# A change to a kernel

A Trainium2 kernel in Tile for eight cores. Each change is traced through the code before it is run; then its result is given, and at the end why.

## The inputs

From the reference program:

~~~python
kernel_name = 'mk_prb_d1_jaxref_r4_d312bd'
~~~

The reference program's inputs, by name, type and shape, before any split over the cores:

~~~text
L0_attn_x: bfloat16 [8, 1024, 256]
L0_attn_Wq: bfloat16 [256, 256]
L0_attn_Wk: bfloat16 [256, 256]
L0_attn_Wv: bfloat16 [256, 256]
L0_attn_Wo: bfloat16 [256, 256]
L0_ffn_col_emb: bfloat16 [16, 256]
L0_ffn_gate_w1: bfloat16 [256, 128]
L0_ffn_gate_b1: bfloat16 [128]
L0_ffn_gate_w2: bfloat16 [128, 16]
L0_ffn_gate_b2: bfloat16 [16]
L0_ffn_W_cols: bfloat16 [16, 256, 64]
L0_ffn_b_cols: bfloat16 [16, 64]
L0_ffn_proj_w: bfloat16 [1024, 256]
L0_ffn_proj_b: bfloat16 [256]
L0_ffn_ln_g: bfloat16 [256]
L0_ffn_ln_b: bfloat16 [256]
~~~

## The kernel

This version passes the check below.

~~~python
import numpy as np
import concourse.bass as bass
from concourse import mybir
from concourse.libnrt import (
    PhysicalAddress,
    get_dma_mask_from_physical,
    logical_to_physical_core_id,
)
BF = mybir.dt.bfloat16
F32 = mybir.dt.float32
F16 = mybir.dt.float16
AF = mybir.ActivationFunctionType
OP = mybir.AluOpType
AX = mybir.AxisListType
ET = mybir.EngineType
SHIFT = 40.0
SUM_LO = 1e-32
SUM_HI = 1e35
def input_shard_spec():
    return {"L0_attn_x": (("core_a", "core_b", "hbm"), None, None)}
def _rope_tables():
    inv = 1.0 / 10000.0 ** (np.arange(0, 16, 2, dtype=np.float64) / 16)
    ang = np.outer(np.arange(1024, dtype=np.float64), inv)
    full = np.concatenate([ang, ang], axis=1).T
    full = np.tile(full, (8, 1))
    return np.stack([np.cos(full), np.sin(full)], axis=1).astype(np.float16)
def _ident_rot():
    import ml_dtypes
    m = np.zeros((128, 256), np.float32)
    m[:, :128] = np.eye(128)
    for p in range(128):
        i = p % 16
        if i < 8:
            m[p + 8, 128 + p] = -1.0
        else:
            m[p - 8, 128 + p] = 1.0
    return m.astype(ml_dtypes.bfloat16)
def _masks():
    m = np.zeros((128, 10), np.float32)
    for p in range(128):
        m[p, (p // 16) % 2] = 1.0
        m[p, 2 + p // 16] = 1.0
    return m
def _steps():
    steps = []
    for g in range(2):
        for m in range(2):
            for kb in range(6):
                steps.append(("A", 2 * g + m, [(0, g, m, 1, kb, max(4, kb), 8 - max(4, kb))]))
            steps.append(("A", 2 * g + m, [(0, g, m, 1, 6, 6, 2), (256, g, m, 1, 7, 7, 1)]))
    for g in range(2):
        for m in range(2):
            steps.append(("B", 4 + g, [(0, g, m, 1, 0, 2, 2), (256, g, m, 1, 1, 2, 2)]))
            steps.append(("B", 4 + g, [(0, g, m, 1, 2, 2, 2), (256, g, m, 1, 3, 3, 1)]))
    steps.append(("D", 6, [(0, 0, 0, 2, 0, 0, 1), (256, 1, 0, 2, 0, 0, 1)]))
    for g in range(2):
        steps.append(("C", 7 + g, [(0, g, 0, 2, 0, 1, 1), (256, g, 0, 2, 1, 1, 1)]))
    return steps
def kernel(tc, ins, outs):
    nc = tc.nc
    out = outs[0]
    I = {k[3:]: v for k, v in ins.items()}
    x = I["attn_x"]
    cs_d = nc.inline_tensor(_rope_tables())
    ir_d = nc.inline_tensor(_ident_rot())
    mk_d = nc.inline_tensor(_masks())
    with (
        tc.sbuf_pool(name="cst", bufs=1) as P1,
        tc.sbuf_pool(name="wk", bufs=3) as P2,
        tc.sbuf_pool(name="pp", bufs=6) as PP,
        tc.psum_pool(name="big", bufs=3) as PB,
        tc.psum_pool(name="av", bufs=1) as PA,
        tc.psum_pool(name="misc", bufs=1) as PM,
    ):
        def sb(shape, dt, name):
            return P1.tile(shape, dt, name=name)
        xs = sb([128, 8, 256], BF, "xs")
        xv = x[0].rearrange("(t p) d -> p t d", p=128)
        ir = sb([128, 256], BF, "ir")
        W = {n: sb([128, 2, 256], BF, n) for n in ("Wq", "Wk", "Wv", "Wo")}
        Wc = sb([128, 2, 16, 64], BF, "Wc")
        wcv = I["ffn_W_cols"][:, :, :].rearrange("c (k p) n -> k p c n", p=128)
        gw1 = sb([128, 2, 128], BF, "gw1")
        b1 = sb([128, 1], BF, "b1")
        bc8 = sb([8, 128], BF, "bc8")
        cs = sb([128, 2, 1024], F16, "cs")
        mk = sb([128, 10], F32, "mk")
        gw2 = sb([128, 16], BF, "gw2")
        ce = sb([16, 256], BF, "ce")
        gb2 = sb([128, 16], BF, "gb2")
        pw = sb([128, 8, 256], BF, "pw")
        bcs = {n: sb([128, 256], BF, n) for n in ("proj_b", "ln_g", "ln_b")}
        def kp(n):
            return I[n][:, :].rearrange("(k p) d -> p k d", p=128)
        nc.sync.dma_start(out=xs[:, 0:4, :], in_=xv[:, 0:4, :])
        nc.sync.dma_start(out=xs[:, 4:8, :], in_=xv[:, 4:8, :])
        nc.gpsimd.dma_start(out=ir[:], in_=ir_d[:, :])
        nc.sync.dma_start(out=W["Wk"][:], in_=kp("attn_Wk"))
        nc.gpsimd.dma_start(out=ce[:], in_=I["ffn_col_emb"][:, :])
        nc.gpsimd.dma_start(out=bc8[:], in_=I["ffn_b_cols"][:, :].rearrange("(j c) n -> j (c n)", c=2))
        nc.gpsimd.dma_start(out=b1[:], in_=I["ffn_gate_b1"][:].unsqueeze(1))
        nc.gpsimd.dma_start(out=mk[:], in_=mk_d[:, :])
        nc.sync.dma_start(out=W["Wq"][:], in_=kp("attn_Wq"))
        nc.sync.dma_start(out=gw1[:], in_=kp("ffn_gate_w1"))
        nc.sync.dma_start(out=Wc[:, 0], in_=wcv[0])
        nc.sync.dma_start(out=Wc[:, 1], in_=wcv[1])
        nc.sync.dma_start(out=cs[:], in_=cs_d[:, :, :])
        nc.sync.dma_start(out=W["Wv"][:], in_=kp("attn_Wv"))
        nc.sync.dma_start(out=W["Wo"][:], in_=kp("attn_Wo"))
        nc.sync.dma_start(out=gw2[:], in_=I["ffn_gate_w2"][:, :])
        nc.sync.dma_start(out=gb2[:], in_=I["ffn_gate_b2"][:].partition_broadcast(128))
        nc.sync.dma_start(out=pw[:], in_=I["ffn_proj_w"][:, :].rearrange("(j p) d -> p j d", p=128))
        for n in ("proj_b", "ln_g", "ln_b"):
            nc.sync.dma_start(out=bcs[n][:], in_=I["ffn_" + n][:].partition_broadcast(128))
        ident = ir[:, 0:128]
        eps = sb([128, 1], F32, "eps")
        nc.vector.memset(eps[:], 1e-5)
        wz = sb([128, 512], BF, "wz")
        nc.vector.memset(wz[:], 0.0)
        va = sb([128, 8, 16, 32], BF, "va")
        nc.gpsimd.memset(va[:], 1.0)
        rank16 = sb([128, 16], F32, "rank16")
        nc.gpsimd.iota(rank16[:], pattern=[[-1, 16]], base=16, channel_multiplier=0, allow_small_or_imprecise_dtypes=True)
        st = sb([128, 8, 6], F32, "st")
        mv = sb([128, 8, 2], F32, "mv")
        rstd = sb([128, 8], F32, "rstd")
        xn = sb([128, 8, 256], BF, "xn")
        xnT = sb([128, 2, 1024], BF, "xnT")
        WT = {n: sb([128, 2, 2, 2, 128], BF, n + "T") for n in ("Wq", "Wk")}
        bcT = sb([128, 8], F32, "bcT")
        hT = sb([128, 1024], BF, "hT")
        ge = sb([128, 8, 1024], BF, "ge")
        kT = sb([128, 2, 1024], BF, "kT")
        qm = sb([128, 2, 2, 1024], BF, "qm")
        junk = sb([128, 256], F32, "junk")
        sums = sb([128, 2, 2], F32, "sums")
        msq = sb([128, 2], F32, "msq")
        nmr = sb([128, 8], F32, "nmr")
        def act_stats(t):
            i = t - 6
            nc.scalar.activation(junk[:], xs[:, t, :], AF.Square, accum_out=sums[:, 1, i:i + 1])
            nc.scalar.activation(junk[:], xs[:, t, :], AF.Identity, accum_out=sums[:, 0, i:i + 1])
        def norm(t):
            nc.vector.tensor_scalar(xn[:, t, :], xs[:, t, :], mv[:, t, 0:1], rstd[:, t:t + 1], OP.subtract, OP.mult)
        def norm_act(t):
            nc.scalar.activation(xn[:, t, :], xs[:, t, :], AF.Identity, bias=nmr[:, t:t + 1], scale=rstd[:, t:t + 1])
        def xn_tr(hf, pool, tag):
            tp = pool.tile([128, 2, 512], BF, name="tp", tag=tag)
            for t in range(4):
                for k in range(2):
                    nc.tensor.transpose(tp[:, k, t * 128:(t + 1) * 128], xn[:, 4 * hf + t, k * 128:(k + 1) * 128], ident)
            tps.append(tp)
        def xn_cp(hf):
            nc.vector.tensor_copy(out=xnT[:, :, 512 * hf:512 * hf + 512], in_=tps[hf][:])
        tps = []
        wps = {}
        def wt(n):
            ps = PB.tile([128, 2, 2, 256], F32, name="wps", tag="big")
            for ki in range(2):
                for do in range(2):
                    nc.tensor.matmul(ps[:, ki, do, :], W[n][:, do, ki * 128:(ki + 1) * 128], ir[:], start=(do == 0), stop=True, skip_group_check=True)
            wps[n] = ps
        def wt_cp(n, eng):
            dst = WT[n][:].rearrange("p a b c d -> p (a b c d)")
            src = wps[n][:].rearrange("p a b c -> p (a b c)")
            if eng is nc.scalar:
                nc.scalar.activation(dst, src, AF.Copy)
            else:
                nc.vector.tensor_copy(out=dst, in_=src)
        def half_mm(dst, w_of_k, c):
            for k in range(2):
                nc.tensor.matmul(dst, w_of_k(k), xnT[:, k, c * 512:(c + 1) * 512], start=(k == 0), stop=(k == 1))
        def rope(n, g, c0, w=512, pool=PB, tag="big"):
            pa = pool.tile([128, 2, w], F32, name="pa", tag=tag)
            cc = slice(c0, c0 + w)
            for r in range(2):
                for k in range(2):
                    first = k == 0 and (w == 512 or r == 0)
                    nc.tensor.matmul(pa[:, r, :], WT[n][:, k, g, r, :], xnT[:, k, cc], start=first, stop=True, skip_group_check=True)
            t1 = P2.tile([128, 2, w], BF, name="t1", tag="t1")
            nc.vector.tensor_tensor(t1[:], pa[:], cs[:, :, cc], OP.mult)
            if n == "Wk":
                nc.vector.tensor_tensor(kT[:, g, cc], t1[:, 0, :], t1[:, 1, :], OP.add)
            else:
                qr = P2.tile([128, w], BF, name="qr", tag="qr")
                nc.vector.tensor_tensor(qr[:], t1[:, 0, :], t1[:, 1, :], OP.add)
                for m in range(2):
                    nc.vector.tensor_scalar(qm[:, g, m, cc], qr[:], mk[:, m:m + 1], None, OP.mult)
        def rope_q(n, g, quarter):
            rope(n, g, 256 * quarter, 256, PM, "misc")
        def gelu_col(j):
            pc = PB.tile([128, 2, 512], F32, name="pc", tag="big")
            for c in range(2):
                half_mm(pc[:, c, :], lambda k: Wc[:, k, 2 * j:2 * j + 2, :].rearrange("p c n -> p (c n)"), c)
            nc.scalar.activation(ge[:, j, :], pc[:].rearrange("p a b -> p (a b)"), AF.Gelu, bias=bcT[:, j:j + 1])
        f = sb([128, 8, 256], F32, "f")
        xT = sb([128, 2, 1024], BF, "xT")
        chT = sb([128, 2, 2, 16], BF, "chT")
        L = sb([128, 8, 16], F32, "L")
        fs = sb([128, 8], F32, "fs")
        wts = sb([128, 8, 16], BF, "wts")
        wT = sb([16, 1024], BF, "wT")
        wbc = sb([128, 8, 1024], BF, "wbc")
        xpb = sb([128, 8, 256], BF, "xpb")
        xlb = sb([128, 8, 256], BF, "xlb")
        wd = nc.dram_tensor("w_bounce", [16, 1024], BF)
        VOT = sb([128, 2, 2, 256], BF, "VOT")
        sq = sb([16, 256], F32, "sq")
        ss = sb([16, 1], F32, "ss")
        rn = sb([16, 1], F32, "rn")
        c1 = sb([16, 256], F32, "c1")
        sm = sb([16, 1], F32, "sm")
        hi = sb([16, 2, 256], BF, "hi")
        fst = sb([128, 8], F32, "fst")
        def bg_v(t2, pool=PM, tag="misc"):
            pv = pool.tile([128, 2, 256], F32, name="pv", tag=tag)
            for t in range(2):
                tt = 2 * t2 + t
                for k in range(2):
                    nc.tensor.matmul(pv[:, t, :], xnT[:, k, tt * 128:(tt + 1) * 128], VOT[:, 0, k, :], start=(t == 0 and k == 0), stop=True, skip_group_check=True)
            for t in range(2):
                dst = va[:, 2 * t2 + t].rearrange("p (c m) (f d) -> p c (m f) d", m=2, d=16)[:, :, 0:4:3, :]
                nc.vector.tensor_copy(out=dst, in_=pv[:, t].rearrange("p (c m d) -> p c m d", m=2, d=16))
        def bg_x(hf, pool=PM, tag="misc"):
            tp = pool.tile([128, 2, 512], BF, name="tp2", tag=tag)
            for t in range(4):
                for k in range(2):
                    nc.tensor.transpose(tp[:, k, t * 128:(t + 1) * 128], xs[:, 4 * hf + t, k * 128:(k + 1) * 128], ident)
            nc.vector.tensor_copy(out=xT[:, :, 512 * hf:512 * hf + 512], in_=tp[:])
        def bg_ce(pool, tag):
            tp = pool.tile([128, 2, 2, 16], BF, name="tpc", tag=tag)
            for k in range(2):
                for a in range(2):
                    nc.tensor.transpose(tp[:, k, a, :], hi[:, a, k * 128:(k + 1) * 128], ident[0:16, 0:16])
            nc.vector.tensor_copy(out=chT[:], in_=tp[:])
        def ce_prep():
            nc.vector.tensor_scalar(rn[:], rn[:], 1e-12, None, OP.max)
            nc.vector.reciprocal(out=rn[:], in_=rn[:])
            nc.vector.tensor_scalar(c1[:], ce[:], rn[:], None, OP.mult)
            nc.vector.tensor_reduce(out=sm[:], in_=c1[:], axis=AX.X, op=OP.add)
            nc.vector.tensor_scalar(sm[:], sm[:], 1.0 / 256, None, OP.mult)
            nc.vector.tensor_scalar(c1[:], c1[:], sm[:], None, OP.subtract)
            nc.vector.tensor_copy(out=hi[:, 0, :], in_=c1[:])
            nc.vector.tensor_tensor(hi[:, 1, :], c1[:], hi[:, 0, :], OP.subtract)
            nc.vector.tensor_tensor(fst[:], fst[:], rstd[:], OP.mult)
            nc.vector.tensor_scalar(fst[:], fst[:], 1e-12, None, OP.max)
            nc.vector.reciprocal(out=fst[:], in_=fst[:])
            nc.vector.tensor_tensor(fs[:], fst[:], rstd[:], OP.mult)
        pro = tc.manual_schedule(engines={ET.PE, ET.Activation, ET.DVE})
        pro.__enter__()
        nc.scalar.preload_act_table_set("sqrt_and_others")
        wp = PB.tile([128, 2, 512], F32, name="wp", tag="big")
        for i in range(8):
            nc.tensor.matmul(wp[:, i % 2, :], wz[:, 0:128], wz[:], start=True, stop=True)
        wt("Wk")
        wt("Wq")
        for t in range(6):
            nc.vector.bn_stats(out=st[:, t, :], in_=xs[:, t, :])
            if t:
                nc.vector.bn_aggr(out=mv[:, t - 1, :], in_=st[:, t - 1, :])
        nc.vector.bn_aggr(out=mv[:, 5, :], in_=st[:, 5, :])
        act_stats(6)
        act_stats(7)
        nc.vector.tensor_scalar(mv[:, 6:8, 0], sums[:, 0, :], 1.0 / 256, None, OP.mult)
        nc.vector.tensor_tensor(msq[:], mv[:, 6:8, 0], mv[:, 6:8, 0], OP.mult)
        nc.vector.scalar_tensor_tensor(mv[:, 6:8, 1], sums[:, 1, :], 1.0 / 256, msq[:], OP.mult, OP.subtract)
        nc.scalar.activation(rstd[:], mv[:, :, 1], AF.Sqrt, bias=eps[:])
        nc.vector.reciprocal(out=rstd[:], in_=rstd[:])
        nc.vector.scalar_tensor_tensor(nmr[:, 6:8], mv[:, 6:8, 0], -1.0, rstd[:, 6:8], OP.mult, OP.mult)
        for t in range(6):
            norm(t)
        for t in range(6, 8):
            nc.gpsimd.tensor_scalar(xn[:, t, :], xs[:, t, :], rstd[:, t:t + 1], nmr[:, t:t + 1], OP.mult, OP.add)
        nc.scalar.activation(fst[:], mv[:, :, 1], AF.Sqrt, scale=256.0)
        nc.scalar.activation(junk[0:16, :], ce[:], AF.Square, accum_out=ss[:])
        nc.scalar.activation(rn[:], ss[:], AF.Sqrt)
        nc.scalar.preload_act_table_set("gelu_and_others")
        for i in range(3):
            nc.tensor.matmul(wp[:, i % 2, :], wz[:, 0:128], wz[:], start=True, stop=True)
        xn_tr(0, PM, "misc")
        xn_cp(0)
        xn_tr(1, PA, "av")
        wt_cp("Wk", nc.scalar)
        xn_cp(1)
        wt_cp("Wq", nc.scalar)
        hps = PB.tile([128, 2, 512], F32, name="hps", tag="big")
        half_mm(hps[:, 0, :], lambda k: gw1[:, k, :], 0)
        half_mm(hps[:, 1, :], lambda k: gw1[:, k, :], 1)
        pt = PM.tile([128, 8], BF, name="pt", tag="misc")
        nc.tensor.transpose(pt[:], bc8[:], ident[0:8, 0:8])
        nc.vector.tensor_copy(out=bcT[:], in_=pt[:])
        nc.scalar.activation(hT[:], hps[:].rearrange("p a b -> p (a b)"), AF.Gelu, bias=b1[:])
        gelu_col(0)
        rope("Wk", 0, 0)
        gelu_col(1)
        rope("Wq", 0, 512)
        ce_prep()
        for j in range(2, 8):
            gelu_col(j)
            if j == 7:
                vo = PM.tile([128, 2, 2, 2, 128], BF, name="vo", tag="misc")
                for a, n in enumerate(("Wv", "Wo")):
                    for ki in range(2):
                        for do in range(2):
                            nc.tensor.transpose(vo[:, a, ki, do, :], W[n][:, do, ki * 128:(ki + 1) * 128], ident)
                nc.vector.tensor_copy(out=VOT[:].rearrange("p a b c -> p (a b c)"), in_=vo[:].rearrange("p a b c d -> p (a b c d)"))
        bg_ce(PA, "av")
        bg_v(0, PA, "av")
        bg_v(1)
        pre = nc.scalar.preload_act_table_set("natural_log_exp_and_others")
        pro.__exit__(None, None, None)
        aft = tc.issue_after(pre.ins)
        aft.__enter__()
        gl = sb([128, 8, 16], F32, "gl")
        mx = sb([128, 8], F32, "mx")
        ex = sb([128, 8, 16], F32, "ex")
        eq = sb([128, 8, 16], F32, "eq")
        mr = sb([128, 8], F32, "mr")
        se = sb([128, 8], F32, "se")
        b3 = lambda a: a.unsqueeze(1).to_broadcast([128, 8, 16])
        b8 = lambda a: a.unsqueeze(2).to_broadcast([128, 8, 16])
        pgs = []
        def gate_a(part):
            if part == 0:
                pgs.append(PM.tile([128, 8, 32], F32, name="pg", tag="misc"))
            pg = pgs[0]
            first = part == 0
            for t in range(4 * part, 4 * part + 4):
                tt = slice(t * 128, (t + 1) * 128)
                nc.tensor.matmul(pg[:, t, 16:32], hT[:, tt], gw2[:], start=first, stop=True, skip_group_check=True)
                first = False
                for k in range(2):
                    for a in range(2):
                        nc.tensor.matmul(pg[:, t, 0:16], xT[:, k, tt], chT[:, k, a, :], start=False, stop=True, skip_group_check=True)
            if part == 0:
                return
            nc.vector.tensor_tensor(gl[:], pg[:, :, 16:32], b3(gb2[:]), OP.add)
            nc.vector.tensor_tensor(L[:], pg[:, :, 0:16], b8(fs[:]), OP.mult)
            nc.vector.tensor_scalar(gl[:], gl[:], -43.0, None, OP.max)
        def gate_a2():
            nc.scalar.activation(gl[:], gl[:], AF.Exp, scale=-1.0)
            nc.scalar.activation(gl[:], gl[:], AF.Ln, bias=1.0)
            nc.scalar.activation(gl[:], gl[:], AF.Exp, scale=-1.0)
        def gate_b():
            nc.vector.tensor_tensor(L[:], L[:], gl[:], OP.add)
            nc.vector.tensor_reduce(out=mx[:], in_=L[:], axis=AX.X, op=OP.max)
            nc.vector.tensor_tensor(L[:], L[:], b8(mx[:]), OP.subtract)
            nc.vector.scalar_tensor_tensor(eq[:], L[:], 0.0, b3(rank16[:]), OP.is_ge, OP.mult)
            nc.vector.tensor_reduce(out=mr[:], in_=eq[:], axis=AX.X, op=OP.max)
            nc.vector.tensor_tensor(eq[:], eq[:], b8(mr[:]), OP.is_ge)
        def gate_b2():
            nc.scalar.activation(ex[:], L[:], AF.Exp)
        def gate_c():
            nc.vector.tensor_reduce(out=se[:], in_=ex[:], axis=AX.X, op=OP.add)
            nc.vector.reciprocal(out=se[:], in_=se[:])
            nc.vector.tensor_tensor(wts[:], eq[:], b8(se[:]), OP.mult)
        def bg_w():
            tp = PM.tile([16, 1024], BF, name="tpw", tag="misc")
            for t in range(8):
                nc.tensor.transpose(tp[:, t * 128:(t + 1) * 128], wts[:, t, :], ident)
            nc.vector.tensor_copy(out=wT[:], in_=tp[:])
            nc.sync.dma_start(out=wd[:, :], in_=wT[:])
            for h in (1, 0):
                ts = slice(512 * h, 512 * h + 512)
                for c2 in range(2):
                    nc.sync.dma_start(
                        out=wbc[64 * c2:64 * c2 + 64, :, ts],
                        in_=wd[:, ts].rearrange("(j c) t -> c j t", c=2)[c2].partition_broadcast(64),
                    )
        def bg_comb(h, q):
            ts = slice(512 * h, 512 * h + 512)
            js = slice(2 * q, 2 * q + 2)
            nc.vector.tensor_tensor(ge[:, js, ts], ge[:, js, ts], wbc[:, js, ts], OP.mult)
        def bg_pre(t):
            nc.gpsimd.tensor_tensor(xpb[:, t, :], xn[:, t, :], bcs["proj_b"][:], OP.add)
            nc.gpsimd.tensor_tensor(xlb[:, t, :], xs[:, t, :], bcs["ln_b"][:], OP.add)
        pys = {}
        def bg_y(t, half):
            if half == 0:
                pys[t] = [PM.tile([128, 256], F32, name="py", tag="misc")]
            py = pys[t][0]
            for j in range(4 * half, 4 * half + 4):
                nc.tensor.matmul(py[:], ge[:, j, t * 128:(t + 1) * 128], pw[:, j, :], start=(j == 0), stop=(j == 7))
            if half == 0:
                return
            y = P2.tile([128, 256], F32, name="y", tag="y")
            nc.vector.tensor_tensor(y[:], py[:], xpb[:, t, :], OP.add)
            s6 = P2.tile([128, 6], F32, name="s6", tag="s6")
            m2 = P2.tile([128, 2], F32, name="m2", tag="m2")
            r2 = P2.tile([128, 1], F32, name="r2", tag="r2")
            nc.vector.bn_stats(out=s6[:], in_=y[:])
            nc.vector.bn_aggr(out=m2[:], in_=s6[:])
            pys[t] = (y, m2, r2)
        def bg_r(t):
            y, m2, r2 = pys[t]
            nc.scalar.activation(r2[:], m2[:, 1:2], AF.Ln, bias=eps[:])
            nc.scalar.activation(r2[:], r2[:], AF.Exp, scale=-0.5)
        def bg_z(t):
            y, m2, r2 = pys[t]
            z = P2.tile([128, 256], BF, name="z", tag="z")
            nc.vector.tensor_scalar(z[:], y[:], m2[:, 0:1], r2[:], OP.subtract, OP.mult)
            nc.vector.tensor_tensor(z[:], z[:], bcs["ln_g"][:], OP.mult)
            nc.vector.tensor_tensor(f[:, t, :], z[:], xlb[:, t, :], OP.add)
        oT = {}
        ck = sb([128, 2, 5, 2], F32, "ck")
        amx = sb([128, 2, 512], BF, "amx")
        amn = sb([128, 2, 512], BF, "amn")
        nc.gpsimd.memset(amx[:], 1.0)
        nc.gpsimd.memset(amn[:], 1.0)
        cmx = sb([128, 2], F32, "cmx")
        cmn = sb([128, 2], F32, "cmn")
        okb = sb([128, 1], BF, "okb")
        one = sb([128, 16], BF, "one")
        nc.vector.memset(one[:], 1.0)
        flag = sb([16, 16], F32, "flag")
        flags = sb([16, 8, 16], F32, "flags")
        bad = sb([1, 1], mybir.dt.int32, "bad")
        steps = _steps()
        avt = {}
        Ps = {}
        def do_scores(b):
            _, _, items = steps[b]
            for half in range(2):
                sc = PB.tile([128, 2, 512], F32, name="sc", tag="big")
                P = PP.tile([128, 2, 512], BF, name="P", tag="P")
                Ps[b, half] = (sc, P)
                for n, (off, g, m0, nm, kb, qb0, nqb) in enumerate(items):
                    for c in range(2):
                        i = 2 * half + c
                        pr = slice(32 * i, 32 * i + 32)
                        nc.tensor.matmul(
                            sc[:, c, off:off + 128 * nqb * nm],
                            kT[pr, g, kb * 128:(kb + 1) * 128],
                            qm[pr, g, m0:m0 + nm, qb0 * 128:(qb0 + nqb) * 128],
                            start=(n == 0), stop=True, skip_group_check=True,
                            tile_position=(32 * i, 0),
                        )
            w = max(off + 128 * nqb * nm for (off, g, m0, nm, kb, qb0, nqb) in items)
            for half in range(2):
                sc, P = Ps[b, half]
                nc.scalar.activation(P[:, :, 0:w], sc[:, :, 0:w], AF.Exp, bias=-SHIFT, scale=0.25)
                diag = [it for it in items if it[4] == it[5]]
                if len(diag) == 2 and diag[1][0] == 256 and diag[0][3] == 2:
                    diag = [(0, 0, 0, 4, 0, 0, 1)]
                for (off, g, m0, nm, kb, qb0, nqb) in diag:
                    blk = P[:, :, off:off + 128 * nm].rearrange("p b (h q) -> p b h q", h=nm)
                    nc.gpsimd.affine_select(blk, blk, pattern=[[0, 2], [0, nm], [1, 128]], compare_op=OP.is_ge, fill=0.0, base=0, channel_multiplier=-1)
        def cols(name, m, c, w=128):
            return {"A": slice(c, c + w), "B": slice(256 * m + c, 256 * m + c + w), "C": slice(128 * m, 128 * m + 128), "D": slice(256 * m + c, 256 * m + c + w)}[name]
        def do_av(b):
            name, grp, items = steps[b]
            first = b == 0 or steps[b - 1][1] != grp
            if first:
                pool, tag = (PB, "big") if grp in (6, 8) else (PA, "av")
                avt[grp] = pool.tile([128, 256 if name == "C" else 512], F32, name="avp", tag=tag)
            av = avt[grp]
            for (off, g, m0, nm, kb, qb0, nqb) in items:
                for m in range(m0, m0 + nm):
                    w = 128 * nqb
                    src = off + w * (m - m0)
                    dst = cols(name, m, {"A": 128 * (qb0 - 4), "B": 128 * (qb0 - 2), "C": 0, "D": 128 * g}[name], w)
                    for i in range(4):
                        nc.tensor.matmul(
                            av[32 * i:32 * i + 32, dst],
                            va[:, kb, 8 * g + 2 * i + m, :],
                            Ps[b, i // 2][1][:, i % 2, src:src + w],
                            start=first, stop=True, skip_group_check=True,
                            tile_position=(0, 32 * i),
                        )
                    first = False
            if b == len(steps) - 1 or steps[b + 1][1] != grp:
                w = av.shape[1]
                rc = P2.tile([128, w], BF, name="rc", tag="rc")
                nc.vector.tensor_scalar(rc[:], av[:], 1e-36, None, OP.max)
                parts = [(items[0][2], slice(0, 512))] if name == "A" else [(m, slice(m * w // 2, (m + 1) * w // 2)) for m in range(2)]
                avt[grp] = (av, rc, parts)
        def widen(grp):
            _, rc, parts = avt[grp]
            for m, c in parts:
                n = c.stop - c.start
                nc.vector.tensor_tensor(amx[:, m, 0:n], amx[:, m, 0:n], rc[:, c], OP.max)
                nc.vector.tensor_tensor(amn[:, m, 0:n], amn[:, m, 0:n], rc[:, c], OP.min)
        def extremes(grp):
            if grp == 4:
                hi_, lo_ = amx[:], amn[:]
            else:
                hi_ = lo_ = avt[grp][1][:].rearrange("p (m c) -> p m c", m=2)
            nc.vector.tensor_reduce(out=ck[:, :, grp - 4, 0], in_=hi_, axis=AX.X, op=OP.max)
            nc.vector.tensor_reduce(out=ck[:, :, grp - 4, 1], in_=lo_, axis=AX.X, op=OP.min)
        def norm(grp):
            av, rc, parts = avt[grp]
            Rs = P1.tile(list(av.shape), BF, name="Rs", tag="Rs")
            rf = P1.tile(list(av.shape), F32, name="rf", tag="rf")
            nc.vector.stream_shuffle(Rs[:], rc[:], [(p + 16) % 32 for p in range(32)])
            nc.vector.reciprocal(out=rf[:], in_=Rs[:])
            oT[grp] = sb(list(av.shape), BF, f"oT{grp}")
            for m, c in parts:
                nc.vector.scalar_tensor_tensor(oT[grp][:, c], av[:, c], mk[:, m:m + 1], rf[:, c], OP.mult, OP.mult)
        PIECES = {"A0": (4, 5), "A1": (6, 7), "B": (2, 3), "C": (1,), "D": (0,)}
        ovw = out[:, :, :].rearrange("r (t p) d -> p t r d", p=128)
        land = {n: sb([128, 8, len(ts), 256], BF, "land" + n) for n, ts in PIECES.items()}
        resp = {n: sb([128, len(ts), 256], BF, "res" + n) for n, ts in PIECES.items()}
        pos = {}
        def fin2(n, pool=PM, tag="misc", gs=(0, 1)):
            ts = PIECES[n]
            name = n[0]
            if 0 in gs:
                pos[n] = pool.tile([128, len(ts), 256], F32, name="po", tag=tag)
            po = pos[n]
            for i, t in enumerate(ts):
                for g in gs:
                    for m in range(2):
                        src, c = {"A": (2 * g + m, 128 * (t - 4)), "B": (4 + g, 128 * (t - 2)), "C": (7 + g, 0), "D": (6, 128 * g)}[name]
                        nc.tensor.matmul(po[:, i, :], oT[src][:, cols(name, m, c)], VOT[:, 1, g, :], start=(i == 0 and g == 0 and m == 0), stop=True, skip_group_check=True)
            if 1 in gs:
                nc.vector.tensor_tensor(resp[n][:], po[:], f[:, ts[0]:ts[-1] + 1, :], OP.add)
        def send(n):
            ts = PIECES[n]
            sem = cc.sems[list(PIECES).index(n)]
            for arm in tc.SwitchCoreId([ET.Pool, ET.SP]):
                rank = arm.logical % 8
                base = arm.logical - rank
                def phys(r):
                    return logical_to_physical_core_id(base + r, arm.node_id_4, trn_type="TRN2")
                def mask(r):
                    return get_dma_mask_from_physical(phys(r), phys(0))
                if rank != 0:
                    pa = PhysicalAddress.from_phys(phys(0), node_id=arm.node_id_4)
                    cc.remote_dma(
                        land[n][:, rank], resp[n][:],
                        remote_sem=sem, pid=pa.pnc, routing_id=pa.rid, dma_engine_mask=mask(rank),
                    )
                else:
                    nc.sync.dma_start(out=ovw[:, ts[0]:ts[-1] + 1, 0, :], in_=resp[n][:])
                    cc.wait_entry_barrier(synchronizes=[land[n][:]])
                    cnt = sum(bin(mask(r)).count("1") for r in range(1, 8))
                    cc.wait_inc(sem, cnt, acquire=[land[n][:]])
                    for i, t in enumerate(ts):
                        nc.sync.dma_start(out=ovw[:, t, 1:8, :], in_=land[n][:, 1:8, i, :])
        def check_sums():
            nc.vector.tensor_reduce(out=cmx[:], in_=ck[:, :, :, 0], axis=AX.X, op=OP.max)
            nc.vector.tensor_reduce(out=cmn[:], in_=ck[:, :, :, 1], axis=AX.X, op=OP.min)
            nc.vector.tensor_scalar(cmx[:], cmx[:], SUM_HI, None, OP.is_le)
            nc.vector.scalar_tensor_tensor(cmx[:], cmn[:], SUM_LO, cmx[:], OP.is_ge, OP.mult)
            nc.vector.tensor_tensor(cmx[:, 0:1], cmx[:, 0:1], mk[:, 1:2], OP.mult)
            nc.vector.scalar_tensor_tensor(okb[:], cmx[:, 1:2], mk[:, 0:1], cmx[:, 0:1], OP.mult, OP.add)
            pf = PB.tile([16, 16], F32, name="pf", tag="big")
            nc.tensor.matmul(pf[:], one[:], okb[:].to_broadcast([128, 16]), start=True, stop=True)
            nc.vector.tensor_copy(out=flag[:], in_=pf[:])
        def share_flag():
            sem = cc.sems[len(PIECES)]
            inc = cc.remote_dma_broadcast_einops(flags[:], flag[:], remote_sem=sem, repeat="R p f -> S p R f")
            cc.wait_inc(sem, inc, acquire=[flags[:]])
        def exact():
            neg = ge[:, 0, :]
            pb = ge[:, 1, :]
            pt2 = ge[:, 2, :].rearrange("p (k q) -> p k q", k=8)
            res = ge[:, 4:6, :].rearrange("p a (t d) -> p (a t) d", d=256)
            with tc.sbuf_pool(name="exact", bufs=1) as PE1:
                key = cs[:, 0, :]
                nc.gpsimd.iota(key, pattern=[[1, 1024]], base=0, channel_multiplier=-1, allow_small_or_imprecise_dtypes=True)
                thr = PE1.tile([128, 1], F32, name="thr")
                nc.vector.memset(thr[:], 0.0)
                ve = PE1.tile([128, 8, 17], BF, name="ve")
                nc.vector.memset(ve[:], 1.0)
                with tc.For_i(0, 8, 1) as t:
                    nc.vector.tensor_scalar(neg, key, thr[:], -1e30, OP.is_gt, OP.mult)
                    nc.vector.tensor_scalar(thr[:], thr[:], 128.0, None, OP.add)
                    qx = ge[:, 6, 0:256].rearrange("p (g q) -> p g q", g=2)
                    nc.vector.tensor_tensor(qx, qm[:, :, 0, bass.ds(t * 128, 128)], qm[:, :, 1, bass.ds(t * 128, 128)], OP.add)
                    ot = PE1.tile([128, 256], BF, name="ot")
                    with tc.For_i(0, 2, 1) as g:
                        kg = ge[:, 3, :]
                        nc.vector.tensor_copy(out=kg, in_=kT[:, bass.ds(g, 1), :].rearrange("p g k -> p (g k)"))
                        with tc.For_i(0, 4, 1) as i, tc.For_i(0, 2, 1) as m01:
                            qe = PE1.tile([128, 128], BF, name="qe")
                            nc.vector.tensor_scalar(qe[:], qx[:, bass.ds(g, 1), :].rearrange("p g q -> p (g q)"), mk[:, bass.ds(i * 2 + m01 + 2, 1)], None, OP.mult)
                            nc.vector.tensor_copy(out=ve[:, :, 0:16], in_=va[:].rearrange("p k h d -> p k (h d)")[:, :, bass.ds(g * 256 + i * 64 + m01 * 48, 16)])
                            sc = PB.tile([128, 1024], F32, name="xsc", tag="big")
                            for c in range(2):
                                nc.tensor.matmul(sc[:, 512 * c:512 * c + 512], qe[:], kg[:, 512 * c:512 * c + 512], start=True, stop=True)
                            sm = PE1.tile([128, 1024], F32, name="sm")
                            nc.vector.tensor_tensor(sm[:], sc[:], neg, OP.add)
                            m = PE1.tile([128, 1], F32, name="m")
                            nc.vector.tensor_reduce(out=m[:], in_=sm[:], axis=AX.X, op=OP.max)
                            nc.vector.tensor_scalar(m[:], m[:], -0.25, None, OP.mult)
                            nc.scalar.activation(pb, sm[:], AF.Exp, bias=m[:], scale=0.25)
                            tp = PM.tile([128, 8, 128], BF, name="xtp", tag="misc")
                            for kb in range(8):
                                nc.tensor.transpose(tp[:, kb, :], pb[:, 128 * kb:128 * kb + 128], ident)
                            nc.vector.tensor_copy(out=pt2, in_=tp[:])
                            av = PA.tile([128, 17], F32, name="xav", tag="av")
                            for kb in range(8):
                                nc.tensor.matmul(av[:], pt2[:, kb, :], ve[:, kb, :], start=(kb == 0), stop=(kb == 7))
                            nc.vector.reciprocal(out=m[:], in_=av[:, 16:17])
                            nc.vector.tensor_scalar(ot[:, bass.ds(g * 128 + i * 32 + m01 * 16, 16)], av[:, 0:16], m[:], None, OP.mult)
                    tp2 = PM.tile([128, 2, 128], BF, name="xto", tag="misc")
                    for k in range(2):
                        nc.tensor.transpose(tp2[:, k, :], ot[:, k * 128:(k + 1) * 128], ident)
                    oT2 = PE1.tile([128, 2, 128], BF, name="oT2")
                    nc.vector.tensor_copy(out=oT2[:], in_=tp2[:])
                    po = PA.tile([128, 256], F32, name="xpo", tag="av")
                    for k in range(2):
                        nc.tensor.matmul(po[:], oT2[:, k, :], VOT[:, 1, k, :], start=(k == 0), stop=(k == 1))
                    nc.vector.tensor_tensor(res[:, bass.ds(t, 1), :].rearrange("p t d -> p (t d)"), po[:], f[:, bass.ds(t, 1), :].rearrange("p t d -> p (t d)"), OP.add)
            with tc.collective(replica_groups=[list(range(8))], shared_outs=[land[n][:] for n in PIECES], sems=len(PIECES)) as c2:
                for n, sem in zip(PIECES, c2.sems):
                    ts = PIECES[n]
                    inc = c2.remote_dma_broadcast_einops(
                        land[n][:].rearrange("p r t d -> p r (t d)"), res[:, ts[0]:ts[-1] + 1, :].rearrange("p t d -> p (t d)"),
                        remote_sem=sem, repeat="R p f -> S p R f",
                    )
                    c2.wait_inc(sem, inc, acquire=[land[n][:]])
                    for i, t in enumerate(ts):
                        nc.sync.dma_start(out=ovw[:, t], in_=land[n][:, :, i, :])
        slots = {}
        def at(b, fn, *args):
            slots.setdefault(b, []).append((fn, args))
        at(0, bg_x, 0, PA, "av")
        at(0, rope_q, "Wk", 0, 2)
        at(1, bg_x, 1, PA, "av")
        at(1, rope_q, "Wk", 0, 3)
        at(2, bg_v, 2)
        at(3, gate_a, 0)
        at(3, gate_a, 1)
        at(4, bg_v, 3)
        at(4, gate_a2)
        at(5, rope_q, "Wk", 1, 0)
        at(5, gate_b)
        at(6, rope_q, "Wk", 1, 1)
        at(6, gate_b2)
        at(7, rope_q, "Wq", 1, 2)
        at(7, gate_c)
        at(8, norm, 0)
        at(9, bg_w)
        at(10, rope_q, "Wq", 1, 3)
        at(11, rope_q, "Wk", 1, 2)
        at(12, rope_q, "Wk", 1, 3)
        at(13, rope_q, "Wq", 0, 1)
        at(14, rope_q, "Wq", 1, 0)
        at(15, norm, 1)
        for t in range(8):
            at(6 + t, bg_pre, t)
        for i in range(4):
            at(14 + i // 2, bg_comb, 1, i)
            at(16 + i, bg_comb, 0, i)
        for t, a in ((4, 16), (5, 17), (6, 18), (7, 19), (2, 21), (3, 23), (1, 24), (0, 26)):
            at(a, bg_y, t, 0)
            at(a, bg_y, t, 1)
            at(a + 1, bg_r, t)
            at(a + 2, bg_z, t)
        at(20, rope_q, "Wq", 1, 1)
        at(22, norm, 2)
        at(25, rope_q, "Wq", 0, 0)
        at(29, norm, 3)
        at(30, fin2, "A0")
        at(30, send, "A0")
        at(31, fin2, "A1")
        at(31, send, "A1")
        at(33, norm, 4)
        for grp, b in enumerate((10, 20, 27, 32, 34)):
            at(b, widen, grp)
        at(35, extremes, 4)
        N = len(steps)
        with tc.collective(replica_groups=[list(range(8))], shared_outs=[land[n][:] for n in PIECES] + [flags[:]], sems=len(PIECES) + 1) as cc, tc.manual_schedule(engines={ET.PE, ET.Activation, ET.DVE}):
            for b in range(N):
                do_scores(b)
                if 2 <= b < N - 1:
                    do_av(b - 2)
                    for fn, args in slots.get(b, ()):
                        fn(*args)
                elif b < 2:
                    for fn, args in slots.get(b, ()):
                        fn(*args)
            norm(5)
            do_av(N - 3)
            fin2("B", PB, "big")
            send("B")
            norm(6)
            do_av(N - 2)
            fin2("D", PB, "big")
            send("D")
            extremes(5)
            extremes(6)
            norm(7)
            do_av(N - 1)
            fin2("C", PB, "big", (0,))
            norm(8)
            fin2("C", gs=(1,))
            extremes(7)
            extremes(8)
            check_sums()
            send("C")
            share_flag()
        aft.__exit__(None, None, None)
        allf = sb([1, 1], F32, "allf")
        nc.vector.tensor_reduce(out=allf[:], in_=flags[0:1, :, 0:1], axis=AX.XY, op=OP.min)
        nc.vector.tensor_scalar(bad[:], allf[:], 127.5, None, OP.is_lt)
        rv = nc.values_load(bad[0:1, 0:1], min_val=0, max_val=1)
        with tc.If(rv > 0):
            exact()
~~~

## The check

Each version is built for the chip and then run in the instruction-level simulator with its race detector on. The run must end, and the outputs must be finite and agree with the reference within bounds. A version can fail by a data race, a semaphore race, a deadlock, NaN or inf, wrong values, a read of memory that it has not written, or a refusal by the build. The simulator fills memory that was never written with NaN and refuses most reads of bytes that still belong to an earlier tile. Tile gives a tile its slot at its first write; tiles of one tag take their slots in the order in which the code first writes them, while other ready work may be reordered; a deadlock over slots is found when the kernel is built.

## Change 1, to the kernel above

~~~diff
--- before.py
+++ after.py
@@ -41,6 +41,12 @@
         m[p, (p // 16) % 2] = 1.0
         m[p, 2 + p // 16] = 1.0
     return m
+def _spread():
+    import ml_dtypes
+    m = np.zeros((128, 2, 128), np.float32)
+    for p in range(128):
+        m[p, 1 - (p // 16) % 2, (p // 32) * 32 + (p + 16) % 32] = 1.0
+    return m.astype(ml_dtypes.bfloat16)
 def _steps():
     steps = []
     for g in range(2):
@@ -64,9 +70,11 @@
     cs_d = nc.inline_tensor(_rope_tables())
     ir_d = nc.inline_tensor(_ident_rot())
     mk_d = nc.inline_tensor(_masks())
+    pm_d = nc.inline_tensor(_spread())
     with (
         tc.sbuf_pool(name="cst", bufs=1) as P1,
         tc.sbuf_pool(name="wk", bufs=3) as P2,
+        tc.sbuf_pool(name="nm", bufs=2) as P3,
         tc.sbuf_pool(name="pp", bufs=6) as PP,
         tc.psum_pool(name="big", bufs=3) as PB,
         tc.psum_pool(name="av", bufs=1) as PA,
@@ -86,6 +94,7 @@
         cs = sb([128, 2, 1024], F16, "cs")
         mk = sb([128, 10], F32, "mk")
         gw2 = sb([128, 16], BF, "gw2")
+        pm = sb([128, 2, 128], BF, "pm")
         ce = sb([16, 256], BF, "ce")
         gb2 = sb([128, 16], BF, "gb2")
         pw = sb([128, 8, 256], BF, "pw")
@@ -107,6 +116,7 @@
         nc.sync.dma_start(out=cs[:], in_=cs_d[:, :, :])
         nc.sync.dma_start(out=W["Wv"][:], in_=kp("attn_Wv"))
         nc.sync.dma_start(out=W["Wo"][:], in_=kp("attn_Wo"))
+        nc.sync.dma_start(out=pm[:], in_=pm_d[:, :, :])
         nc.sync.dma_start(out=gw2[:], in_=I["ffn_gate_w2"][:, :])
         nc.sync.dma_start(out=gb2[:], in_=I["ffn_gate_b2"][:].partition_broadcast(128))
         nc.sync.dma_start(out=pw[:], in_=I["ffn_proj_w"][:, :].rearrange("(j p) d -> p j d", p=128))
@@ -237,9 +247,9 @@
             nc.vector.tensor_scalar(rn[:], rn[:], 1e-12, None, OP.max)
             nc.vector.reciprocal(out=rn[:], in_=rn[:])
             nc.vector.tensor_scalar(c1[:], ce[:], rn[:], None, OP.mult)
-            nc.vector.tensor_reduce(out=sm[:], in_=c1[:], axis=AX.X, op=OP.add)
-            nc.vector.tensor_scalar(sm[:], sm[:], 1.0 / 256, None, OP.mult)
-            nc.vector.tensor_scalar(c1[:], c1[:], sm[:], None, OP.subtract)
+            nc.vector.tensor_reduce(out=sm, in_=c1[:], axis=AX.X, op=OP.add)
+            nc.vector.tensor_scalar(sm, sm, 1.0 / 256, None, OP.mult)
+            nc.vector.tensor_scalar(c1[:], c1[:], sm, None, OP.subtract)
             nc.vector.tensor_copy(out=hi[:, 0, :], in_=c1[:])
             nc.vector.tensor_tensor(hi[:, 1, :], c1[:], hi[:, 0, :], OP.subtract)
             nc.vector.tensor_tensor(fst[:], fst[:], rstd[:], OP.mult)
@@ -402,6 +412,8 @@
             nc.vector.tensor_tensor(z[:], z[:], bcs["ln_g"][:], OP.mult)
             nc.vector.tensor_tensor(f[:, t, :], z[:], xlb[:, t, :], OP.add)
         oT = {}
+        neg1 = sb([128, 1], F32, "neg1")
+        nc.vector.memset(neg1[:], -1.0)
         ck = sb([128, 2, 5, 2], F32, "ck")
         amx = sb([128, 2, 512], BF, "amx")
         amn = sb([128, 2, 512], BF, "amn")
@@ -451,8 +463,7 @@
             name, grp, items = steps[b]
             first = b == 0 or steps[b - 1][1] != grp
             if first:
-                pool, tag = (PB, "big") if grp in (6, 8) else (PA, "av")
-                avt[grp] = pool.tile([128, 256 if name == "C" else 512], F32, name="avp", tag=tag)
+                avt[grp] = PA.tile([128, 256 if name == "C" else 512], F32, name="avp", tag="av")
             av = avt[grp]
             for (off, g, m0, nm, kb, qb0, nqb) in items:
                 for m in range(m0, m0 + nm):
@@ -470,10 +481,14 @@
                     first = False
             if b == len(steps) - 1 or steps[b + 1][1] != grp:
                 w = av.shape[1]
-                rc = P2.tile([128, w], BF, name="rc", tag="rc")
-                nc.vector.tensor_scalar(rc[:], av[:], 1e-36, None, OP.max)
+                rc = P3.tile([128, w], BF, name="rc", tag="rc")
+                num = P3.tile([128, w], F32, name="num", tag="num")
+                nc.vector.tensor_copy(out=num[:], in_=av[:])
+                rm = P1.tile([128, w], F32, name="rm", tag="rm")
+                nc.gpsimd.tensor_scalar(rm[:], num[:], 1e-36, None, OP.max)
+                nc.gpsimd.tensor_tensor(rc[:], rm[:], neg1[:].to_broadcast([128, w]), OP.pow)
                 parts = [(items[0][2], slice(0, 512))] if name == "A" else [(m, slice(m * w // 2, (m + 1) * w // 2)) for m in range(2)]
-                avt[grp] = (av, rc, parts)
+                avt[grp] = (num, rc, parts)
         def widen(grp):
             _, rc, parts = avt[grp]
             for m, c in parts:
@@ -488,14 +503,12 @@
             nc.vector.tensor_reduce(out=ck[:, :, grp - 4, 0], in_=hi_, axis=AX.X, op=OP.max)
             nc.vector.tensor_reduce(out=ck[:, :, grp - 4, 1], in_=lo_, axis=AX.X, op=OP.min)
         def norm(grp):
-            av, rc, parts = avt[grp]
-            Rs = P1.tile(list(av.shape), BF, name="Rs", tag="Rs")
-            rf = P1.tile(list(av.shape), F32, name="rf", tag="rf")
-            nc.vector.stream_shuffle(Rs[:], rc[:], [(p + 16) % 32 for p in range(32)])
-            nc.vector.reciprocal(out=rf[:], in_=Rs[:])
-            oT[grp] = sb(list(av.shape), BF, f"oT{grp}")
-            for m, c in parts:
-                nc.vector.scalar_tensor_tensor(oT[grp][:, c], av[:, c], mk[:, m:m + 1], rf[:, c], OP.mult, OP.mult)
+            num, rc, parts = avt[grp]
+            R = PM.tile(list(num.shape), F32, name="R", tag="misc")
+            for n, (m, c) in enumerate(parts):
+                nc.tensor.matmul(R[:, c], pm[:, m, :], rc[:, c], start=(n == 0), stop=True, skip_group_check=True)
+            oT[grp] = sb(list(num.shape), BF, f"oT{grp}")
+            nc.vector.tensor_tensor(oT[grp][:], num[:], R[:], OP.mult)
         PIECES = {"A0": (4, 5), "A1": (6, 7), "B": (2, 3), "C": (1,), "D": (0,)}
         ovw = out[:, :, :].rearrange("r (t p) d -> p t r d", p=128)
         land = {n: sb([128, 8, len(ts), 256], BF, "land" + n) for n, ts in PIECES.items()}
@@ -540,8 +553,8 @@
         def check_sums():
             nc.vector.tensor_reduce(out=cmx[:], in_=ck[:, :, :, 0], axis=AX.X, op=OP.max)
             nc.vector.tensor_reduce(out=cmn[:], in_=ck[:, :, :, 1], axis=AX.X, op=OP.min)
-            nc.vector.tensor_scalar(cmx[:], cmx[:], SUM_HI, None, OP.is_le)
-            nc.vector.scalar_tensor_tensor(cmx[:], cmn[:], SUM_LO, cmx[:], OP.is_ge, OP.mult)
+            nc.vector.tensor_scalar(cmx[:], cmx[:], 1.0 / SUM_LO, None, OP.is_le)
+            nc.vector.scalar_tensor_tensor(cmx[:], cmn[:], 1.0 / SUM_HI, cmx[:], OP.is_ge, OP.mult)
             nc.vector.tensor_tensor(cmx[:, 0:1], cmx[:, 0:1], mk[:, 1:2], OP.mult)
             nc.vector.scalar_tensor_tensor(okb[:], cmx[:, 1:2], mk[:, 0:1], cmx[:, 0:1], OP.mult, OP.add)
             pf = PB.tile([16, 16], F32, name="pf", tag="big")
@@ -553,6 +566,7 @@
             cc.wait_inc(sem, inc, acquire=[flags[:]])
         def exact():
             neg = ge[:, 0, :]
+            sm = wbc[:, 0:2, :].rearrange("p a b -> p (a b)").bitcast(F32)
             pb = ge[:, 1, :]
             pt2 = ge[:, 2, :].rearrange("p (k q) -> p k q", k=8)
             res = ge[:, 4:6, :].rearrange("p a (t d) -> p (a t) d", d=256)
@@ -579,12 +593,11 @@
                             sc = PB.tile([128, 1024], F32, name="xsc", tag="big")
                             for c in range(2):
                                 nc.tensor.matmul(sc[:, 512 * c:512 * c + 512], qe[:], kg[:, 512 * c:512 * c + 512], start=True, stop=True)
-                            sm = PE1.tile([128, 1024], F32, name="sm")
-                            nc.vector.tensor_tensor(sm[:], sc[:], neg, OP.add)
+                            nc.vector.tensor_tensor(sm, sc[:], neg, OP.add)
                             m = PE1.tile([128, 1], F32, name="m")
-                            nc.vector.tensor_reduce(out=m[:], in_=sm[:], axis=AX.X, op=OP.max)
+                            nc.vector.tensor_reduce(out=m[:], in_=sm, axis=AX.X, op=OP.max)
                             nc.vector.tensor_scalar(m[:], m[:], -0.25, None, OP.mult)
-                            nc.scalar.activation(pb, sm[:], AF.Exp, bias=m[:], scale=0.25)
+                            nc.scalar.activation(pb, sm, AF.Exp, bias=m[:], scale=0.25)
                             tp = PM.tile([128, 8, 128], BF, name="xtp", tag="misc")
                             for kb in range(8):
                                 nc.tensor.transpose(tp[:, kb, :], pb[:, 128 * kb:128 * kb + 128], ident)
@@ -631,14 +644,14 @@
         at(6, gate_b2)
         at(7, rope_q, "Wq", 1, 2)
         at(7, gate_c)
-        at(8, norm, 0)
-        at(9, bg_w)
+        at(9, norm, 0)
+        at(8, bg_w)
         at(10, rope_q, "Wq", 1, 3)
         at(11, rope_q, "Wk", 1, 2)
         at(12, rope_q, "Wk", 1, 3)
         at(13, rope_q, "Wq", 0, 1)
         at(14, rope_q, "Wq", 1, 0)
-        at(15, norm, 1)
+        at(16, norm, 1)
         for t in range(8):
             at(6 + t, bg_pre, t)
         for i in range(4):
@@ -652,12 +665,12 @@
         at(20, rope_q, "Wq", 1, 1)
         at(22, norm, 2)
         at(25, rope_q, "Wq", 0, 0)
-        at(29, norm, 3)
-        at(30, fin2, "A0")
-        at(30, send, "A0")
-        at(31, fin2, "A1")
-        at(31, send, "A1")
-        at(33, norm, 4)
+        at(30, norm, 3)
+        at(31, fin2, "A0")
+        at(31, send, "A0")
+        at(32, fin2, "A1")
+        at(32, send, "A1")
+        at(34, norm, 4)
         for grp, b in enumerate((10, 20, 27, 32, 34)):
             at(b, widen, grp)
         at(35, extremes, 4)
@@ -672,21 +685,21 @@
                 elif b < 2:
                     for fn, args in slots.get(b, ()):
                         fn(*args)
+            do_av(N - 3)
             norm(5)
-            do_av(N - 3)
             fin2("B", PB, "big")
             send("B")
+            do_av(N - 2)
             norm(6)
-            do_av(N - 2)
             fin2("D", PB, "big")
             send("D")
-            extremes(5)
-            extremes(6)
+            do_av(N - 1)
             norm(7)
-            do_av(N - 1)
             fin2("C", PB, "big", (0,))
             norm(8)
             fin2("C", gs=(1,))
+            extremes(5)
+            extremes(6)
             extremes(7)
             extremes(8)
             check_sums()
~~~

### Trace

1. Hunks in order.
- `_spread`, `pm_d`, `pm`: a bf16 [128,2,128] constant, 512 bytes per partition, loaded on the SP queue.
- Pool `nm` (`P3`, bufs=2): will hold `rc` and `num`.
- `ce_prep`: `sm[:]` becomes `sm`.
- `neg1`: [128,1] F32, set to -1.
- `do_av`: every `avp` now in `PA` tag "av". `av` is copied to `num` on DVE, then Pool computes `rm` (tag in `P1`, one slot) and `rc = rm ** -1`. `avt[grp]` holds `(num, rc, parts)`.
- `norm`: shuffle and reciprocal replaced by matmuls into `R` (`PM`, "misc") and one DVE multiply.
- `check_sums`: limits inverted.
- `exact`: `sm` aliases `wbc`.
- Slots: `norm` moves one step later for groups 0, 1, 3 and 4; `bg_w` goes to 8; fin2/send of A0 and A1 go to 31 and 32.
- Tail: `do_av` precedes `norm`; `extremes(5)` and `extremes(6)` move after `fin2("C", gs=(1,))`.

2. `pm` content. For p=0 the parity is 0, so `m[0, 1, 16] = 1.0`; for p=16, `m[16, 0, 0] = 1.0`. For m=0 only odd-half rows feed even-half outputs, so R[0] = rc[16], and rows of parity 1 receive 0. The old code masked with `mk[:, m:m+1]` and shuffled by 16 inside each 32, which gives the same value. Numerator rows of `rc` can reach about 1e36 after the clamp at 1e-36. That is finite in bf16, and they meet zero weights. The value is sound.

3. `R` shape. Group A has one part covering 0:512, one bank of 2 KiB. B has two parts, 0:256 and 256:512; `start=(n == 0)` clears the bank once, and the second part finds its bits clear and overwrites, as the Trainium skill's PSUM page describes. The DVE multiply reads `num` from SBUF and `R` from PSUM, so only one PSUM input. Legal.

4. Pool operands. `nc.gpsimd.tensor_scalar(rm[:], num[:], ...)` and the `tensor_tensor` with `neg1` read and write SBUF only, so GpSimd's ban on PSUM is respected; that is why `num` exists. Both work on the same partitions. The Trainium skill does not say whether `OP.pow` is available there, so the printed lines do not refuse it.

5. `sm` in `ce_prep`. The name there is `sm = sb([16, 1], F32, "sm")` from the outer kernel, since the alias in `exact` is local. A tile object is passed instead of `sm[:]`. Whether the builder converts a bare tile is not shown. This stays an open risk of a refusal, with no printed line settling it.

6. Alias in `exact`: `wbc[:, 0:2, :]` is 2048 bf16, which bitcasts to 1024 F32, the shape of `sc`. `wbc` was last read by `bg_comb`, and Tile tracks the dependency. It is written before it is read in each trip. Closed.

7. `check_sums`: `rc` is now 1/sum, so sum >= 1e-32 becomes rc <= 1e32, and sum <= 1e35 becomes rc >= 1e-35. `amx` and `amn` start at 1.0, within both. Matches.

8. Step numbering, needed for slot lifetimes. Group A takes 7 steps for each of groups 0 to 3: steps 0..27. Group 4 takes 28..31, group 5 takes 32..35, then D (6) is step 36, C (7) is 37 and C (8) is 38. N=39. In the loop `do_av(b - 2)` runs for b=2..37, so steps 0..35. Group 0 closes at b=8, with `norm(0)` at 9 and widen at 10. Group 1 closes at b=15, norm 16, widen 20. Group 2 closes at 22, norm 22, widen 27. Group 3 closes at 29, norm 30, widen 32. Group 4 closes at 33, norm and widen 34. Group 5 closes at 37.

9. Slots of `rc` (two). Group 2 at b=22 needs one of groups 0 and 1 free; both have passed norm and widen (10 and 20). Group 3 at 29: groups 1 and 2 are free. Group 4 at 33: group 3 was freed at 32. Group 5 at 37: group 4 was freed at 34, since `extremes(4)` at 35 reads `amx` and `amn`, not `rc`. The loop closes with no shortage.

10. "misc" and "av" in the loop. At b=9 `R` follows `bg_w`'s `tpw` at b=8, whose reader is the DVE copy to `wT`. At b=16 `norm(1)` is registered before `bg_y(4)`, which opens and finishes its `py` within the same slot. "av" for each group is released by the DVE copy into `num`. No crossing seen here.

11. The tail, in written order: `do_scores(38)`, `do_av(36)` (writes `rc6`), `norm(5)`, fin2 B, `do_av(37)` (writes `rc7`), `norm(6)`, fin2 D, `do_av(38)` (writes `rc8`), `norm(7)`, fin2 C for g=0, `norm(8)`, fin2 C for g=1, `extremes(5)`, `extremes(6)`. Question: where does `rc7` get a slot?
- `rc5` holds one slot. Its readers are `norm(5)` and `extremes(5)`, through `hi_ = lo_ = avt[grp][1][:]`; index 1 of `(num, rc, parts)` is `rc`.
- `rc6` holds the other, and its readers are `norm(6)` and `extremes(6)`.
- `rc7` therefore waits until `extremes(5)` or `extremes(6)` has run.

12. Can either run first? Both are `nc.vector.tensor_reduce` on DVE, inside `tc.manual_schedule(engines={ET.PE, ET.Activation, ET.DVE})`, so DVE keeps written order. Ahead of them in that order is the multiply of `norm(7)`, `tensor_tensor(oT[grp][:], num[:], R[:], OP.mult)`. Its `R` comes from a PE matmul reading `rc7`. `rc7` is written by Pool, which waits for the slot. The cycle is `rc7` write → release of `rc5` or `rc6` → `extremes(5)`/`extremes(6)` → `norm(7)` multiply → `R` matmul → `rc7` write. Nothing breaks it: Pool may reorder, but the DVE order is fixed.

13. Comparison with the version before: `rc` had three slots there, and `extremes(5)` and `extremes(6)` stood ahead of `norm(7)`, so `rc7` took the third slot and `rc8` followed the release of `rc5`. Both supports were removed together. `num` itself is not part of the cycle: `num7` needs `num5`, freed by `norm(5)`, and `num8` needs `num6`, freed by `norm(6)`.

14. SBUF space: removed are `Rs` 1 KiB, `rf` 2 KiB, three `rc` of 1 KiB and the exact-path `sm` of 4 KiB. Added are `rc` 2 KiB, `num` 4 KiB, `rm` 2 KiB and `pm` 0.5 KiB. No growth problem.

15. Weighing. The slot cycle over tag "rc" holds on every schedule that keeps DVE in written order, and would be found while the kernel is built. The bare `sm` tile and the pow operator are only possible refusals. The forecast is a deadlock at group 7's `rc`.

Verdict before the run: it deadlocks (chance of passing: 4 in 100).

### Result

The version deadlocked.

~~~text
concourse.bass_interp.DeadlockException: Deadlock detected!
Tile rc_4015 (needed by I-4020, InstTensorTensor from kernel.py::489) is waiting for a slot of tag 'rc' (without tag= or offset=, a tile's tag is its name) of pool 'nm' (bufs=2); all of that tag's slots are held by rc_3169, rc_3208.
Tile rm_4757 (needed by I-4758, InstTensorScalarPtr from kernel.py::488) is waiting for a slot of tag 'rm' (without tag= or offset=, a tile's tag is its name) of pool 'cst' (bufs=1); all of that tag's slots are held by rm_4018.
If the tiles on a line above must be live at the same time, raise bufs= for their tag or give some of them another tag.
Core 0, ins I-4759, InstTensorTensor from kernel.py::489 deadlocked waiting for instruction I-4758, InstTensorScalarPtr from kernel.py::488 to complete in instruction I-4759
Core 0, ins I-4759, InstTensorTensor from kernel.py::489 deadlocked waiting for instruction I-4020, InstTensorTensor from kernel.py::489 to start in instruction I-4759
Core 0, ins I-4761, InstMatmult from kernel.py::509 deadlocked waiting for instruction I-4020, InstTensorTensor from kernel.py::489 to complete in instruction I-4761
Core 0, ins I-4762, InstMatmult from kernel.py::509 deadlocked waiting for instruction I-4020, InstTensorTensor from kernel.py::489 to complete in instruction I-4762
Core 0, ins I-4762, InstMatmult from kernel.py::509 deadlocked waiting for instruction I-4761, InstMatmult from kernel.py::509 to start in instruction I-4762
Core 0, ins I-4764, InstTensorTensor from kernel.py::511 deadlocked waiting for instruction I-4762, InstMatmult from kernel.py::509 to complete in instruction I-4764
Core 0, ins I-4764, InstTensorTensor from kernel.py::511 deadlocked waiting for instruction I-4761, InstMatmult from kernel.py::509 to complete in instruction I-4764
Core 0, ins I-4766, InstMatmult from kernel.py::527 deadlocked waiting for instruction I-4764, InstTensorTensor from kernel.py::511 to complete in instruction I-4766
[cut]
~~~

## Trying a fix

Steps 11 and 12 found this fault. `rc_4015` is likely group 7's tile, kept out by `rc_3169` and `rc_3208` of groups 5 and 6. `rm_4757` waits behind it. The late `extremes(5)` and `extremes(6)` must precede `norm(7)`; moving them needs no further slots.

~~~diff
--- before.py
+++ after.py
@@ -694,4 +694,6 @@
             fin2("D", PB, "big")
             send("D")
+            extremes(5)
+            extremes(6)
             do_av(N - 1)
             norm(7)
@@ -699,6 +701,4 @@
             norm(8)
             fin2("C", gs=(1,))
-            extremes(5)
-            extremes(6)
             extremes(7)
             extremes(8)
~~~

Both reductions read only `rc5` and `rc6`, so DVE reaches them without `rc7`. Their release and the earlier `R` matmuls of `norm(5)` and `norm(6)` admit `rc7`, then `rc8`; the single `rm` slot follows. `num7` and `num8` need only those two norms. SBUF use stays the same. The remaining risk is in what the deadlock hid: the values from `OP.pow`, the order of Pool work around the sends, and a race. That risk looks small. Chance of passing: 87 in 100.

The patched version passed the check.

The pass confirms that the cycle is gone. The patch cures the fault, though the patched version was not run on a chip. The cause's "must precede `norm(7)`" is too strong for `extremes(6)`: by the code it could also stand between `norm(7)` and `norm(8)`, a place not run. The patch gives up the late place of both reductions, which DVE now takes before group 8's copy into `num`. A third `rc` slot alone would not serve group 8.

## Why change 1 failed

The deciding rule comes from the message and the code: when all slots of its tag are held, a tile gets one only after a tile that holds one has had its last access, read or write. The first kernel was protected by the three slots of `P2`, which served group 7, and by `extremes(5)` standing before `do_av(N - 1)`, which freed one for group 8.

On a chip. The build stops while the instructions are being ordered, so no program exists and nothing reaches a chip.

The trace in hindsight. Steps 11 and 12 decided it, and step 13 names both protections that were lost; the patched version restores only the early place of the reductions and keeps two slots. The step counts recount to 39 steps, with group 5 closing at b=37. Two doubts were left open: the bare `sm` tile in step 5 and `OP.pow` on Pool in step 4. Both lines stay in the patched version, so the check accepts them. The trace did not follow the single `rm` slot into the tail, where the message shows it as a second wait.

To carry over. When a change cuts a tag's bufs or moves readers of its tiles later, list at each new first write which older tiles still have readers, and check whether those readers stand behind that write's own consumer on an engine kept in written order.
